# A change to a kernel

A Trainium2 kernel in raw Bass. Each change is traced through the code before it is run; then its result is given, and at the end why.

## The inputs

The reference program's inputs, by name, type and shape:

~~~text
x: float32 [8, 128, 128]
ctx_1024: float32 [8, 128, 128]
L0_attn_wq: float32 [1024, 128]
L0_attn_wk: float32 [1024, 128]
L0_attn_wv: float32 [1024, 128]
L0_attn_wo: float32 [128, 1024]
L0_xattn_Wq: float32 [128, 128]
L0_xattn_bq: float32 [128]
L0_xattn_Wk: float32 [128, 128]
L0_xattn_bk: float32 [128]
L0_xattn_Wv: float32 [128, 128]
L0_xattn_bv: float32 [128]
L0_ffn_Wg: float32 [128, 8]
L0_ffn_bg: float32 [8]
L0_ffn_We: float32 [128, 128]
L0_ffn_be: float32 [128]
L1_attn_W_attn: float32 [128, 384]
L1_attn_b_attn: float32 [384]
L1_attn_W_proj: float32 [128, 128]
L1_attn_b_proj: float32 [128]
L1_xattn_Wq: float32 [128, 128]
L1_xattn_Wk: float32 [128, 128]
L1_xattn_Wv: float32 [128, 128]
L1_ffn_w_gate: float32 [512, 128]
L1_ffn_w_up: float32 [512, 128]
L1_ffn_w_down: float32 [128, 512]
~~~

## The kernel

This version passes the check below. Parts that the changes do not touch are left out, as marked.

~~~python
from contextlib import ExitStack
import concourse.bass as bass
from concourse import mybir
ALU = mybir.AluOpType
ACT = mybir.ActivationFunctionType
F32 = mybir.dt.float32
F32R = mybir.dt.float32r
F16 = mybir.dt.float16
BF16 = mybir.dt.bfloat16
I32 = mybir.dt.int32
AX_X = mybir.AxisListType.X
P = 128
NB = 8
NTOK = NB * P
H = 16
DH0 = 64
G = 8
DH1 = 8
INNER = 512
NE = 8
NPAIR = NB // 2
TP = 2 * P
HP = 2 * H
QP = HP // 4
VW = 96
# ... lines 26 to 35 stand in the diff
TICKS0 = NQ + 3
T1 = NQ
GAP = 2
SCALE0 = DH0 ** -0.5
SCALE1 = DH1 ** -0.5
# ... lines 41 to 44 left out
NW = INNER * P
def decoder(nc, x_tok, x_T, ctx_T, wq0, wk0, wv0, wo0, xwq0, xbq0, xwk0, xbk0, xwv0, xbv0,
            wge, bge, wqk1, bqk1, wv1, bv1, wp1, bp1, xwq1, xwq1s, xwk1, xwk1s, xwv1,
            wgu, wdn, rot, decay, out):
    v_piece = nc.dram_tensor("v_piece", [NB, H, P, DH0], F32, kind="Internal").ap()
    k_piece = [nc.dram_tensor(f"k_piece{g}", [2, P, N[g] * P], F16, kind="Internal").ap() for g in MIDS]
    q_piece = [nc.dram_tensor(f"q_piece{g}", [3, P, N[g] * P], F16, kind="Internal").ap() for g in MIDS]
    with ExitStack() as ctx:
        def sb(name, shape, dt=F32):
            return ctx.enter_context(nc.sbuf_tensor(name, shape, dt))
        def sem(name):
            return ctx.enter_context(nc.semaphore(name))
        PS = ctx.enter_context(nc.psum_tensor("PS", [P, 8, 512], F32))
        xt = sb("xt", [P, NB, P])
        xT = sb("xT", [P, NTOK])
        cT = sb("cT", [P, NTOK])
# ... lines 61 to 68 left out
        V = sb("V", [P, 2, HP, VW])
        PT = sb("PT", [P, SLOTS_PT, 512])
        On = sb("On", [P, HP, DH0])
        OT = sb("OT", [P, 2, G, P])
        En = sb("En", [P, H, P], F16)
        rowmax = sb("rowmax", [P, P])
        MR = sb("MR", [P, 2, P], F16)
        ident = sb("ident", [P, P])
        ident_b = sb("ident_b", [P, P], BF16)
        maskq = sb("maskq", [P, P], BF16)
        maskk = sb("maskk", [P, P], BF16)
        res = sb("res", [P, NB, P])
# ... lines 81 to 97 left out
        wx1 = sb("wx1", [P, 5, P])
        rot_s = sb("rot_s", [P, 4, P])
        decay_s = sb("decay_s", [P, P])
        wgu_s = sb("wgu_s", [P, 2 * INNER])
        wdn_s = sb("wdn_s", [P, INNER])
# ... lines 103 to 109 stand in the diff
            return arena[:, i * n:(i + 1) * n]
        def flat(x):
            return x.rearrange("p a b -> p (a b)")
        KA = [part(0), part(3)]
        KB = [part(1), part(4)]
        QS = [part(2), part(5)]
        w0f, Vf, af = flat(w0[:]), V[:].rearrange("p a n c -> p (a n c)"), arena[:].bitcast(F32)
        ab = arena[:].bitcast(BF16)
        tB = w0f[:, 0:NTOK]
        mA, mC, kx0, vx0 = (w0f[:, NTOK + i * 512:NTOK + (i + 1) * 512] for i in range(4))
        stacks = [arena[:, 0:12288], arena[:, 12288:24576], Vf[:, 0:4096].bitcast(F16)]
        Kst, Qst = ([st.rearrange("p (i n t) -> p i n t", i=2, n=H)[:, i] for st in stacks] for i in range(2))
        VE = [af[:, 12288 + B0[g] * H * 32:12288 + (B0[g] + N[g]) * H * 32]
              for g in MIDS]
        o1 = Vf[:, 4096:5120].rearrange("p (i c) -> p i c", i=2)
# ... lines 125 to 148 stand in the diff
            return buf[:, n * P:(n + 1) * P]
        def by_column(buf, i):
            v = buf.rearrange("p (n a g t) -> p a g n t", a=2, g=G, t=8)
            return v[:, :, 2 * (i % 4):2 * (i % 4) + 2, :, :]
        def bank(i):
            return PS[:, i, :]
        named = {}
        def s(name):
            if name not in named:
                named[name] = sem(name)
# ... lines 159 to 165 stand in the diff
            banks = PJ[t % QP]
            return ((t // QP + 1, banks[k]),) if t < NQ - QP and k < len(banks) else ()
        def quad_bank(Q):
            return 3 if Q in (1, 3) else 2
        def z_max(b):
            return 4 * b - 3 if b else 0
        def z_out(o):
            return 4 * (o // 2) + 2 + o % 2 - (o // 2 == NB - 1)
# ... lines 174 to 187 stand in the diff
            F = 12 + 2 * N[g]
            steps = {"mid": (0, 2, 3, 4, 5, 6, 7, 8, 9, 11, 12, 13, 14, 15, 17, 18, 19, 20, 21),
                     "late": (0, 2, 3, 4, 6, 7, 9, 10, 11, *range(12, F + 1), F + 1, F + 3)}[kind]
            roots = {"mid": (0, 9, 15), "late": (0, 7, F + 1)}[kind]
            for i in steps:
                if kind == "late" and i == 12:
                    t, k = max((t, k), ffn_from)
                TICKS.setdefault((t, places[k]), []).append((kind, g, i))
                skip = 1 + (WAITS[kind] if i in roots and g in (0, 1, 3) else 0)
                if t >= TICKS0:
                    skip += SLACK[kind].get(i, 0)
                t, k = t + (k + skip) // len(places), (k + skip) % len(places)
                if i == F:
                    FFN_END[g] = t, k
            return t, k
        WAITS = {"mid": 2, "late": 3}
        SLACK = {"mid": {}, "late": {2: 1, 9: 1, 10: 3, 12: 2, 14: 2, 16: 2, 18: 2, 21: 14}}
        at = plan("mid", 0, 4 * LAST[0] + 6, 1, (0, 2))
# ... lines 206 to 212 stand in the diff
            for uses, at in ((q_use, 0), (k_use, 5)):
                for b in range(NB):
                    if 0 <= u - at - u1(b) < 4:
                        uses[b, u - at - u1(b)] = len(q_use) + len(k_use)
# ... lines 217 to 227 left out
        def _(sp):
            sp.dma_start(xT[:], x_T).then_inc(s("ld_x"), 16)
# ... lines 230 to 234 left out
            sp.dma_start(xt[:], x_tok).then_inc(s("ld_wo"), 16)
            sp.dma_start(cT[:], ctx_T).then_inc(s("ld_ctx"), 16)
            for dst, src in ((wx0[:, 0, :], xwq0), (wx0[:, 1, :], xwk0), (wx0[:, 2, :], xwv0),
# ... lines 238 to 241 left out
                sp.dma_start(dst, src).then_inc(s("ld_ctx"), 16)
            sp.dma_start(wgu_s[:], wgu).then_inc(s("ld_late"), 16)
            sp.dma_start(wdn_s[:], wdn).then_inc(s("ld_late"), 16)
            for dst, src in ((bvx0[:], xbv0.partition_broadcast(P)), (wge_s[:], wge),
# ... lines 246 to 249 left out
                sp.dma_start(dst, src).then_inc(s("ld_mid"), 16)
# ... lines 251 to 268 left out
            for h in MIDS:
                cols = slice(B0[h] * P, (B0[h] + N[h]) * P)
# ... lines 271 to 278 left out
                for r in range(2):
                    sp.dma_start(rows(Kst[h], r), k_piece[h].rearrange("i (d n) t -> (i d) (n t)", d=DH1))\
                        .then_inc(s(f"stack_in{h}"), 16)
                sp.wait_ge(s("q_out"), 48 * (h + 1))
                for r in range(2):
# ... lines 284 to 290 stand in the diff
        def tok(x, n=4):
            return x[:, 0:n * P].rearrange("p (b d) -> p b d", b=n)
        def tokens(x, g):
            return x[:, B0[g] * P:(B0[g] + N[g]) * P]
        def batches(x, g):
            return x[:, B0[g]:B0[g] + N[g]]
        def part_of(x, g):
            return x[:, 0:N[g] * P]
        @block.gpsimd
        def _(pool):
            step = [0]
            ts, tt = nc.gpsimd.tensor_scalar, nc.gpsimd.tensor_tensor
            def link(ins):
                step[0] += 1
                ins.then_inc(s("pool_step"), 1)
                pool.wait_ge(s("pool_step"), step[0])
# ... lines 307 to 346 left out
            def ternary(n):
                src, dst = ((wgu_s[:, 0:INNER], wgu_i[:, 0:INNER]),
# ... lines 349 to 351 left out
                ts(dst, src, MAGIC, None, ALU.subtract).then_inc(s("w_int"), 1)
# ... lines 353 to 379 left out
            def late(g, i):
# ... lines 381 to 393 left out
        def _(pe):
            mm, turn = nc.tensor.matmul, nc.tensor.transpose
            def tiles(g, dst, lhsT, rhs, shared=False):
                for b in range(N[g]):
                    c = slice(b * P, (b + 1) * P)
                    m = mm(dst[:, c], lhsT[:, c], rhs if shared else rhs[:, c], start=True, stop=True)
                return m
            def project(p, i):
                w, slot = i // 4, i % 2
                at = projected_at(p, i)
                if p == 0:
                    pe.wait_ge(s("hi"), 2 + i // 2 if i < 8 else 7)
# ... lines 406 to 410 left out
                if i >= 8:
# ... lines 412 to 415 left out
                    mm(bank(at), xh[:, x], w0h[:, 2, cols], start=False, stop=True).then_inc(s("proj_done"), 1)
                    return
                for gi in range(2):
                    g = slice((2 * (i % 4) + gi) * P, (2 * (i % 4) + gi + 1) * P)
                    dst = bank(at)[:, gi * TP:(gi + 1) * TP]
# ... lines 421 to 425 left out
            def scores_q(Q):
# ... lines 427 to 430 left out
                if Q >= 2:
                    pe.wait_ge(s("max_done"), Q if Q > AHEAD - 1 else Q - 1)
                for h in range(4):
                    n, dst = 4 * q + h, bank(quad_bank(Q))[:, h * P:(h + 1) * P]
# ... lines 435 to 437 left out
            def scores_k(Q):
                p, q, b = Q // QP, Q % QP, Q // 4
                if Q:
                    pe.wait_ge(s("exp_done"), Q)
# ... lines 442 to 444 left out
                for h in range(4):
                    n, dst = 4 * q + h, bank(3)[:, h * P:(h + 1) * P]
# ... lines 447 to 450 left out
            def weigh(Q):
                p, q = Q // QP, Q % QP
                pe.wait_ge(s("exp_done"), Q + 1)
                pe.wait_ge(*v_there(p, q))
                if Q:
                    pe.wait_ge(s("norm_done"), Q)
                else:
                    pe.wait_ge(s("v_ones"), 1)
                for j in range(2):
                    for a in range(2):
                        for h in range(2):
                            first, n = (2 * j + a) * VW, 2 * j + h
# ... lines 463 to 466 left out
            def turn_max(b):
# ... lines 468 to 473 left out
                turn(bank(5)[0:H, 0:P], rowmax[:, b * H:(b + 1) * H], ident[:]).then_inc(s("turn_done"), 1)
            def turn_out(o):
                pe.wait_ge(s("turn_free"), z_out(o))
                pe.wait_ge(s("norm_done"), 2 * o + 2)
                for r in range(4):
                    n = 8 * (o % 4) + 2 * r
                    m = turn(bank(5)[:, r * P:(r + 1) * P], On[:, n:n + 2, :], ident[:])
                m.then_inc(s("turn_done"), 1)
            def project_out(b):
# ... lines 483 to 485 left out
                for g in range(G):
                    m = mm(bank(5)[:, 0:P], OT[:, b % 2, g, :], wo[:, g, :], start=(g == 0), stop=(g == G - 1))
                m.then_inc(s("turn_done"), 1)
            def project_next(t, k):
                for p, i in next_projection(t, k):
                    project(p, i)
# ... lines 492 to 498 stand in the diff
                if i == 0:
                    if g == 0:
# ... lines 501 to 503 left out
                        pe.wait_ge(s("ve_done"), g)
                    mm(part_of(bank(6), g), wx0[:, 1, :], tokens(cT, g), start=True, stop=True).then_inc(s("pe_kx0"), 1)
# ... lines 506 to 512 stand in the diff
                    mm(part_of(bank(7), g), wx0[:, 0, :], tokens(xT, g), start=True, stop=True).then_inc(s("pe_q0"), 1)
                if i == 5:
                    pe.wait_ge(s("q0"), g + 1)
                    tiles(g, part_of(bank(6), g), part_of(mA, g), part_of(kx0, g)).then_inc(s("pe_s0"), 1)
                if i == 7:
                    pe.wait_ge(s("exp0"), g + 1)
                    for b in range(N[g]):
                        m = turn(part_of(bank(7), g)[:, b * P:(b + 1) * P], mC[:, b * P:(b + 1) * P], ident[:])
                    m.then_inc(s("pe_p0"), 1)
                if i == 8:
# ... lines 523 to 529 stand in the diff
                        pe.wait_ge(s("ld_mid"), 160)
                    for b in range(N[g]):
                        m = mm(bank(6 + b // 2)[:, (b % 2) * 256:(b % 2) * 256 + P + NE],
# ... lines 533 to 539 stand in the diff
                if i == 20:
                    mm(part_of(bank(6), g), w1[:, 0, :], tokens(xT, g), start=True, stop=True).then_inc(s("pe_q1a"), 1)
                if i == 21:
# ... lines 543 to 550 stand in the diff
                pe.wait_ge(s(f"stack_in{g}"), 64)
# ... lines 552 to 558 stand in the diff
                    n, part_ = 4 * q + h, dst[:, h * P:(h + 1) * P]
                    if of_keys:
                        mm(part_, K[:, n, t], Q[:, n, t], start=False, stop=False)
                        m = mm(part_, En[:, n, :], MR[:, b % 2, :], start=False, stop=(h == 3))
                    else:
                        m = mm(part_, Q[:, n, t], K[:, n, t], start=False, stop=(h == 3))
# ... lines 565 to 571 stand in the diff
                        pe.wait_ge(s("o1_out"), b)
                for r in range(4):
                    g = GROUP[b]
                    n = (b - B0[g]) * H + 4 * q + r
                    m = mm(bank(3)[32 * r:32 * r + 32, q * P:(q + 1) * P], VE[g][:, 32 * n:32 * n + 32],
                           PT[:, v % SLOTS_PT, r * P:(r + 1) * P], start=True, stop=True)
                m.then_inc(s("pv1_done"), 1)
            def scores(u):
                for b in range(NB):
                    if 0 <= u - u1(b) < 4:
# ... lines 582 to 588 stand in the diff
                                pe.wait_ge(s(read), outs)
                        if b:
                            pe.wait_ge(s("mr1_done"), b)
                        turn(bank(4)[0:H, 0:P], rowmax[:, b * H:(b + 1) * H], ident[:])\
                            .then_inc(s("pe_mt1"), 1)
                for b in range(NB):
                    if 5 <= u - u1(b) < 9:
                        scores1(k_use[b, u - u1(b) - 5], b, u - u1(b) - 5, True)
            def outputs(u):
                for b in range(NB):
                    if 6 <= u - u1(b) < 10:
                        weigh1(b, u - u1(b) - 6)
                for b in range(NB):
                    steps = out_step(b, u)
                    if steps:
                        pe.wait_ge(s("mr1_done"), len([c for c in range(NB) if u1(c) + 4 <= u]))
                    if 0 in steps:
                        pe.wait_ge(s("o1_out"), b + 1)
                        if b:
                            pe.wait_ge(s("res1_done"), b)
                        for q in range(4):
                            m = turn(bank(4)[:, q * P:(q + 1) * P], o1[:, b % 2, q * P:(q + 1) * P], ident[:])
                        m.then_inc(s("pe_ot1"), 1)
                    if 1 in steps:
                        pe.wait_ge(s("on1_done"), b + 1)
                        turn(bank(4)[:, 0:P], On1, ident[:]).then_inc(s("pe_on1"), 1)
                    if 2 in steps:
                        pe.wait_ge(s("onT1_done"), b + 1)
                        mm(bank(4)[:, P:2 * P], OnT1, wp1_s[:], start=True, stop=True).then_inc(s("pe_y1"), 1)
            def late(g, i):
                if i == 0:
                    if g == LATES[0]:
                        pe.wait_ge(s("turn_free"), 8 * NPAIR)
# ... lines 622 to 657 stand in the diff
                            pe.wait_ge(s("h_done"), before[-1] + 1)
                        for k in range(2):
                            m = mm(bank(gate_bank(b) + k), x5T[g][:, (b - B0[g]) * P:(b - B0[g] + 1) * P],
                                   wgu_i[:, k * INNER:(k + 1) * INNER], start=True, stop=True)
                        m.then_inc(s("pe_gu"), 1)
# ... lines 663 to 679 stand in the diff
                for kind, g, i in TICKS.get((t, k), ()):
                    (mid if kind == "mid" else late)(g, i)
# ... lines 682 to 684 left out
            for Q in range(AHEAD):
                scores_q(Q)
# ... lines 687 to 722 left out
        def _(act):
            fn = nc.scalar.activation
            act.wait_ge(s("ld_x"), 16)
            fn(xh[:], xT[:], ACT.Copy).then_inc(s("hi"), 1)
            for w in range(3):
                for j in range(2):
                    act.wait_ge(s(("ld_wk", "ld_wq", "ld_wv")[w] + str(j)), 16)
                    cols = slice(512 * j, 512 * j + 512)
                    fn(w0h[:, w, cols], w0[:, w, cols], ACT.Copy).then_inc(s("hi"), 1)
            def empty_projection(p, i):
                at = projected_at(p, i)
                src = bank(at).rearrange("p (g n t) -> p g n t", g=2, t=8)
                act.wait_ge(s("proj_done"), NPROJ * p + i + 1)
                if i < 8:
                    if p >= 2:
                        act.wait_ge(s("sk_done"), QP * (p - 1))
                    dst = by_column((KA, QS)[i // 4][p % 2][0:64, :], i)
# ... lines 740 to 742 left out
                else:
# ... lines 744 to 746 left out
                    fn(v_half(h)[:, (i % 2) * 512:(i % 2) * 512 + 512], bank(at), ACT.Copy)\
                        .then_inc(s("vn_in") if p == 0 else pj_free[i % 2], 1)
            def exp0(Q):
                act.wait_ge(s("sk_done"), Q + 1)
                if Q >= SLOTS_PT:
                    act.wait_ge(s("pv_done"), Q - SLOTS_PT + 1)
                fn(PT[:, Q % SLOTS_PT, :], bank(3), ACT.Exp, scale=SCALE0).then_inc(s("exp_done"), 1)
            def empty_next(t, k):
                for p, i in next_projection(t, k):
# ... lines 756 to 767 stand in the diff
                    fn(part_of(kx0, g), part_of(bank(6), g), ACT.Identity, bias=bx0[:, 1:2]).then_inc(s("kx0"), 1)
                    act.wait_ge(s("pe_vx0"), g + 1)
                    fn(part_of(vx0, g), part_of(bank(7), g), ACT.Copy).then_inc(s("vx0"), 1)
# ... lines 771 to 777 stand in the diff
                if i == 6:
                    act.wait_ge(s("sub0"), g + 1)
                    fn(part_of(mC, g), part_of(mC, g), ACT.Exp, scale=SCALEX).then_inc(s("exp0"), 1)
                if i == 7:
                    act.wait_ge(s("pe_p0"), g + 1)
                    fn(part_of(mA, g), part_of(bank(7), g), ACT.Copy).then_inc(s("p0T"), 1)
# ... lines 784 to 797 stand in the diff
                        act.wait_ge(s("v_out0"), 16 * NPAIR)
                        act.wait_ge(s("v_out1"), 16 * NPAIR)
                    fn(tokens(kph, g), part_of(bank(7), g), ACT.Identity, bias=b1[:, 1:2]).then_inc(s("kp_hi"), 1)
                if i == 20:
                    act.wait_ge(s("pe_q1a"), g + 1)
                    fn(tokens(qph, g), part_of(bank(6), g), ACT.Identity, bias=b1[:, 0:1]).then_inc(s("qp_hi"), 1)
            def scores(u):
                for b in range(NB):
                    if 5 <= u - u1(b) < 9:
                        q = u - u1(b) - 5
                        v, w = 4 * b + q, k_use[b, q]
# ... lines 809 to 816 stand in the diff
                        act.wait_ge(s("pe_on1"), b + 1)
                        fn(OnT1, bank(4)[:, 0:P], ACT.Copy).then_inc(s("onT1_done"), 1)
                    if u - u1(b) == 9:
                        act.wait_ge(s("pv1_done"), 4 * b + 4)
                        if b >= 2:
# ... lines 822 to 839 stand in the diff
                        act.wait_ge(s("gu_scale"), g - 2)
                    for b in gates_at(g, j):
# ... lines 842 to 844 left out
                        fn(th[g][:, b % 2, :], bank(gate_bank(b)), ACT.Silu if g == LATES[-1] else ACT.Tanh,
                           scale=sm8[:, 4, b:b + 1])\
                            .then_inc(s("tanh"), 1)
                    if j:
                        b = B0[g] + j - 1
# ... lines 850 to 856 stand in the diff
                    fn(hb[g][:, b % 2, :], hb[g][:, b % 2, :], ACT.Copy, bias=MAGIC,
                       scale=hs[:, 2 * (g - 3) + b % 2, 2:3]).then_inc(s("h_round"), 1)
                if i == 15 + 2 * N[g]:
                    normalise(g, 2)
            def run(t, k):
                for kind, g, i in TICKS.get((t, k), ()):
                    (mid if kind == "mid" else late)(g, i)
# ... lines 864 to 884 left out
        def _(dve):
            step = [0]
            V_ = nc.vector
            tt, ts, stt = V_.tensor_tensor, V_.tensor_scalar, V_.scalar_tensor_tensor
            def link(ins):
                step[0] += 1
                ins.then_inc(s("dve_step"), 1)
                dve.wait_ge(s("dve_step"), step[0])
            def over(x, n, width):
                return x.unsqueeze(1).broadcast_to([P, n, width])
            def across(x, n, width):
                return x.unsqueeze(2).broadcast_to([P, n, width])
            dve.wait_ge(s("hi"), 1)
            tt(xl[:], xT[:], xh[:].bitcast(F32), ALU.subtract).then_inc(s("lo"), 1)
            for w in range(3):
                for j in range(2):
                    cols = slice(512 * j, 512 * j + 512)
                    dve.wait_ge(s("hi"), 2 * w + j + 2)
# ... lines 903 to 911 left out
            def maxima(Q):
                dve.wait_ge(s("sq_done"), Q + 1)
                V_.reduce_max(rowmax[:, 4 * Q:4 * Q + 4], tok(bank(quad_bank(Q))), AX_X)\
                    .then_inc(s("max_done"), 1)
            def negated_maxima(event, count, src, b, done):
                dve.wait_ge(s(event), count)
                link(ts(MR[0:H, b % 2, :], src[0:H, 0:P], -1.0, None, ALU.mult))
                stt(MR[32:32 + H, b % 2, :], src[0:H, 0:P], -1.0, MR[0:H, b % 2, :],
                    ALU.mult, ALU.subtract).then_inc(s(done), 1)
# ... lines 921 to 926 left out
            def normalize(Q):
                n = 4 * (Q % QP)
                o = bank(4)[:, 0:4 * VW].rearrange("p (n d) -> p n d", n=4)
                dve.wait_ge(s("pv_done"), Q + 1)
                if Q >= QP:
                    dve.wait_ge(s("turn_done"), z_out((Q - QP) // 2) + 1)
# ... lines 933 to 935 left out
            def place_out(o):
# ... lines 937 to 939 left out
                dst = OT[:, b % 2, :, :].rearrange("p g (m t) -> p m g t", t=8)
                if b >= 2 and o % 2 == 0:
                    dve.wait_ge(s("turn_done"), z_y(b - 2) + 1)
                V_.tensor_copy(dst[:, 8 * (o % 2):8 * (o % 2) + 8], src).then_inc(s("turn_free"), 1)
            def add_out(b):
# ... lines 945 to 947 left out
                tt(res[:, b, :], bank(5)[:, 0:P], xt[:, b, :], ALU.add).then_inc(s("turn_free"), 1)
# ... lines 949 to 952 left out
            def moments(g, k, *last):
                if last:
                    dve.wait_ge(*last)
                for b in range(B0[g], B0[g] + N[g]):
                    m = V_.bn_stats(stats[:, b, :], res[:, b, :])
                link(m)
                for b in range(B0[g], B0[g] + N[g]):
# ... lines 960 to 969 stand in the diff
                    moments(g, 0, s("turn_free"), z_y(LAST[g]) + 1)
                if i == 5:
                    dve.wait_ge(s("pe_s0"), g + 1)
                    link(V_.reduce_max(sm8[:, 0, hb4], tok(part_of(bank(6), g), N[g]), AX_X))
                    tt(tok(part_of(mC, g), N[g]), tok(part_of(bank(6), g), N[g]), across(sm8[:, 0, hb4], N[g], P), ALU.subtract).then_inc(s("sub0"), 1)
                if i == 7:
                    dve.wait_ge(s("exp0"), g + 1)
                    link(V_.reduce_sum(sm8[:, 1, hb4], tok(part_of(mC, g), N[g]), AX_X))
                    link(V_.reciprocal(sm8[:, 2, hb4], sm8[:, 1, hb4]))
                if i == 8:
                    dve.wait_ge(s("x1b"), g + 1)
                    dve.wait_ge(s("pe_o0"), g + 1)
                    for j in range(N[g]):
                        b = B0[g] + j
# ... lines 984 to 988 left out
                if i == 13:
# ... lines 990 to 996 left out
                    tt(l4, l4, across(sm8[:, 0, hb4], N[g], NE), ALU.subtract).then_inc(s("gate_sub"), 1)
# ... lines 998 to 1012 left out
                if i == 20:
                    dve.wait_ge(s("qp_hi"), g + 1)
                    stt(tokens(qpl, g), part_of(bank(6), g), b1[:, 0:1], tokens(qph, g), ALU.add, ALU.subtract)\
                        .then_inc(s("qp_lo"), 1)
                if i == 21:
                    dve.wait_ge(s("ve_ones"), 1)
                    dve.wait_ge(s("pe_v1a"), g + 1)
                    tt(VE[g].rearrange("p (b n c) -> p b n c", b=N[g], n=H)[:, :, :, 0:DH1],
                       part_of(bank(7), g).rearrange("p (b n c) -> p b n c", b=N[g], n=H),
                       bv1_s[:].rearrange("p (n c) -> p n c", n=H).unsqueeze(1).broadcast_to([P, N[g], H, DH1]),
                       ALU.add).then_inc(s("ve_done"), 1)
            def scores(u):
                for b in range(NB):
                    if 0 <= u - u1(b) < 4:
# ... lines 1027 to 1034 stand in the diff
                        negated_maxima("pe_mt1", b + 1, bank(4), b, "mr1_done")
            def outputs(u):
                for b in range(NB):
                    if 0 in out_step(b, u):
                        o = bank(4).rearrange("p (n c) -> p n c", n=H)
                        dve.wait_ge(s("pe_ot1"), b + 1)
                        link(V_.reciprocal(rec[:, b % 2, :], o[:, :, DH1]))
                        if b:
                            dve.wait_ge(s("pe_on1"), b)
                        tt(On1.rearrange("p (n c) -> p n c", n=H), o[:, :, 0:DH1],
                           across(rec[:, b % 2, :], H, DH1), ALU.mult).then_inc(s("on1_done"), 1)
                    if 2 in out_step(b, u):
                        dve.wait_ge(s("x3b"), GROUP[b] + 1)
                        dve.wait_ge(s("pe_y1"), b + 1)
# ... lines 1049 to 1055 stand in the diff
                if g != LATES[-1]:
                    link(stt(h, silu, 1.0, bank(gate_bank(b)), ALU.add, ALU.mult))
                    silu = h
                stt(h, bank(gate_bank(b) + 1), sm8[:, 5, b:b + 1], silu, ALU.mult, ALU.mult)\
                    .then_inc(s("h_done"), 1)
                dve.wait_ge(s("h_done"), b + 1)
                link(V_.tensor_reduce(sc[:, 0:1], h, AX_X, ALU.max, apply_absolute_value=True))
# ... lines 1063 to 1069 stand in the diff
                    dve.wait_ge(s("pe_hT"), b - 1)
                ts(hi[g][:, b % 2, :], h, MAGIC + 127.0, MAGIC, ALU.min, ALU.subtract).then_inc(s("h_int"), 1)
# ... lines 1072 to 1100 stand in the diff
                        dve.wait_ge(*normalised(g, 1, j))
                    link(V_.tensor_reduce(sm8[:, 0, hb4], batches(xt, g), AX_X, ALU.max,
                                          apply_absolute_value=True))
                    link(ts(sm8[:, 1, hb4], sm8[:, 0, hb4], 1e-5, 1.0 / 127.0, ALU.max, ALU.mult))
                    link(V_.reciprocal(sm8[:, 2, hb4], sm8[:, 1, hb4]))
                    for j in range(N[g]):
                        b = B0[g] + j
                        m = ts(x5r[g][:, j * P:(j + 1) * P], xt[:, b, :], sm8[:, 2, b:b + 1], MAGIC,
                               ALU.mult, ALU.add)
                    link(m)
                    ts(part_of(x5q[g], g), part_of(x5r[g], g), MAGIC + 127.0, MAGIC, ALU.min, ALU.subtract).then_inc(s("x5q"), 1)
                    last = g == LATES[-1]
                    link(ts(sm8[:, 4, hb4], sm8[:, 1, hb4], wscl[:, 0:1], 1.0 if last else 0.5, ALU.mult, ALU.mult))
# ... lines 1114 to 1138 left out
            for t in range(TICKS0):
# ... lines 1140 to 1150 left out
                if t == 2:
                    dve.wait_ge(s("pe_wsum"), 1)
                    link(ts(wscl[:, 0:3], bank(6)[:, 0:3], 1.0 / NW, 1e-5, ALU.mult, ALU.max))
                    V_.reciprocal(wscl[:, 4:7], wscl[:, 0:3]).then_inc(s("w_scale"), 1)
# ... lines 1155 to 1175 left out
def kernel(**inputs):
# ... lines 1177 to 1187 left out
    scale = base[None, :] ** (pos / f32(512.0))[:, None]
# ... lines 1189 to 1196 left out
    ahead = pos[None, :] - pos[:, None]
# ... lines 1198 to 1226 left out
~~~

## The check

Each version is built for the chip and then run in the instruction-level simulator with its race detector on. The run must end, and the outputs must be finite and agree with the reference within bounds. A version can fail by a data race, a semaphore race, a deadlock, NaN or inf, wrong values, a read of memory that it has not written, or a refusal by the build. The simulator fills memory that was never written with NaN and refuses most reads of bytes that still belong to an earlier tile.

## Change 1, to the kernel above

~~~diff
--- before.py
+++ after.py
@@ -26,10 +26,10 @@
 VN_COLS = DH0 + 4
 NPROJ = 12
 SLOTS_PT = 3
-N = (3, 3, 2, 4, 4)
-B0 = (0, 3, 6, 0, 4)
+N = (3, 3, 2, 4, 2, 2)
+B0 = (0, 3, 6, 0, 4, 6)
 LAST = tuple(b + n - 1 for b, n in zip(B0, N))
-MIDS, LATES = (0, 1, 2), (3, 4)
+MIDS, LATES = (0, 1, 2), (3, 4, 5)
 GROUP = tuple(g for g in MIDS for _ in range(N[g]))
 NQ = NPAIR * QP
 AHEAD = 5
@@ -103,7 +103,7 @@
         wabs = sb("wabs", [P, 4])
         wscl = sb("wscl", [P, 8])
         ones = sb("ones", [P, P])
-        hs = sb("hs", [P, 4, 4])
+        hs = sb("hs", [P, 6, 4])
         sm8 = sb("sm8", [P, 8, NB])
         lgt = sb("lgt", [P, NB, NE])
         def part(i, n=4096):
@@ -125,24 +125,32 @@
         On1, OnT1 = Vf[:, 5120:5120 + P], Vf[:, 5120 + P:5120 + 2 * P]
         VNh = VN[:].bitcast(F16)
         kph, kpl, qph, qpl = (VNh[:, i * NTOK:(i + 1) * NTOK] for i in range(4))
-        def two(first, offset, n, where=af):
-            return dict(zip(LATES, (where[:, x + first:x + first + n] for x in (0, offset))))
-        def ring(both):
-            return {g: x.rearrange("p (i c) -> p i c", i=2) for g, x in both.items()}
-        lA, lC, lD, lE = (dict(zip(LATES, (x, Vf[:, i * 512:(i + 1) * 512])))
+        Onf, OTf = flat(On[:]), OT[:].rearrange("p b g c -> p (b g c)")
+        Onb, wgub = Onf.bitcast(BF16), wgu_s[:].bitcast(BF16)
+        def three(first, offset, n, own, where=af):
+            return {3: where[:, first:first + n], 4: own, 5: where[:, offset + first:offset + first + n]}
+        def ring(sets):
+            return {g: x.rearrange("p (i c) -> p i c", i=2) for g, x in sets.items()}
+        lA, lC, lD, lE = ({3: x, 4: Onf[:, i * TP:(i + 1) * TP], 5: Vf[:, i * 512:(i + 1) * 512]}
                           for i, x in enumerate((mA, mC, kx0, vx0)))
-        kx1, vx1, x5r = (two(i * 512, 6144, 512) for i in range(3))
-        hb, th = (ring(two(1536 + i * 1024, 6144, 1024)) for i in range(2))
-        x5q, x5T = (two(7168 + i * 512, 12288, 512, ab) for i in range(2))
-        hi, hT = (ring(two(8192 + i * 1024, 12288, 1024, ab)) for i in range(2))
-        LBANKS = {3: (5, 6, 7), 4: (4, 0, 1)}
+        kx1, vx1, x5r = (three(i * 512, 6144, 512, Onf[:, (4 + i) * TP:(5 + i) * TP]) for i in range(3))
+        hb, th = (ring(three(1536 + i * 1024, 6144, 1024, OTf[:, i * 1024:(i + 1) * 1024])) for i in range(2))
+        x5q, x5T = (three(7168 + i * 512, 12288, 512, Onb[:, 14 * TP + i * TP:14 * TP + (i + 1) * TP], ab)
+                    for i in range(2))
+        hi, hT = (ring(three(8192 + i * 1024, 12288, 1024, wgub[:, i * 1024:(i + 1) * 1024], ab))
+                  for i in range(2))
+        LTILES = {3: (PS[:, 5, :], PS[:, 6, :], PS[:, 7, :]),
+                  4: (PS[:, 2, 0:TP], PS[:, 2, 0:TP], PS[:, 2, TP:2 * TP]),
+                  5: (PS[:, 4, 0:TP], PS[:, 3, 0:TP], PS[:, 3, TP:2 * TP])}
+        def late_of(b):
+            return LATES[(b >= B0[4]) + (b >= B0[5])]
         def gate_bank(b):
-            return 6 if b < B0[-1] else 2 * (b % 2)
+            return 0 if b in (4, 6) else 6
         def gates_at(g, j):
-            ahead = int(g == LATES[-1])
+            ahead = int(g != LATES[0])
             return [B0[g] + k for k in (range(ahead + 1) if j == 0 else (j + ahead,)) if k < N[g]]
-        def down_bank(b):
-            return LBANKS[LATES[b >= B0[-1]]][0]
+        def down_tile(b):
+            return LTILES[late_of(b)][0]
         wob = flat(wo[:]).bitcast(BF16)
         wgu_i, wdn_i = wob[:, 0:2 * INNER], wob[:, 2 * INNER:3 * INNER]
         def head(buf, n):
@@ -159,7 +167,7 @@
             return named[name]
         qk_in = [sem("qk_in0"), sem("qk_in1")]
         pj_free = [sem("pj_free0"), sem("pj_free1")]
-        s1_free = [sem(f"s1_free{i}") for i in range(3)]
+        s1_free = [sem(f"s1_free{i}") for i in range(2)]
         block = ctx.enter_context(nc.Block())
         PJ = ((0, 1, 2), (3, 4, 5), (6, 7), (8,), (9,), (10,), (11,), ())
         def next_projection(t, k):
@@ -174,14 +182,14 @@
         def z_y(b):
             return 4 * b + 4 - (b == NB - 1)
         def u1(b):
-            return 4 * b + (GAP if b >= B0[-1] else 0)
+            return 4 * b + (GAP if b >= B0[LATES[1]] else 0)
         def out_step(b, u):
             i = u - u1(b) - 10
             return (0, 1, 2) if i == 0 and b == NB - 1 else (i,) if 0 <= i <= 2 and b < NB - 1 else ()
         def normalised(g, k, j):
             if g != LATES[-1]:
                 return s(f"xn{g}"), N[g] * k + j + 1
-            return (s("xn4"), 2 * k + j + 1) if j < 2 else (s("xn4_dve"), 2 * k + j - 1)
+            return (s("xn5"), k + 1) if j == 0 else (s("xn5_dve"), k + 1)
         FFN_END = {}
         TICKS = {}
         def plan(kind, g, t, k, places, ffn_from=(0, 0)):
@@ -206,7 +214,9 @@
         at = plan("mid", 1, *max((at[0] + 1, 0), (4 * LAST[1] + 7, 0)), (0, 1, 2))
         at = plan("mid", 2, *max((at[0] + 1, 0), (4 * LAST[2] + 7, 0)), (1,))
         at = plan("late", 3, *max(at, (T1 + u1(LAST[3]) + 13, 0)), (0, 1))
-        at = max(at, plan("late", 4, T1 + u1(LAST[4]) + 11, 0, (0, 1), FFN_END[3]))
+        after1 = T1 + u1(NB - 1) + 11, 0
+        at = max(at, plan("late", 4, T1 + u1(LAST[4]) + 13, 0, (0, 1), max(FFN_END[3], after1)))
+        at = max(at, plan("late", 5, *after1, (0, 1), FFN_END[4]))
         TICKS1 = at[0] + 1 - T1
         q_use, k_use = {}, {}
         for u in range(TICKS1):
@@ -284,7 +294,7 @@
                     sp.dma_start(rows(Qst[h], r), q_piece[h][r:r + 2].rearrange("i (d n) t -> (i d) (n t)", d=DH1))\
                         .then_inc(s(f"stack_in{h}"), 16)
             for b in range(NB):
-                g = LATES[b >= B0[-1]]
+                g = late_of(b)
                 sp.wait_ge(*normalised(g, 2, b - B0[g]))
                 sp.dma_start(out[b], xt[:, b, :]).then_inc(s("out_sem"), 16)
             sp.wait_ge(s("out_sem"), 16 * NB)
@@ -492,7 +502,7 @@
             def turn_x(g, k, at):
                 for b in range(N[g]):
                     pe.wait_ge(*normalised(g, k, b))
-                    m = turn(bank(at)[:, b * P:(b + 1) * P], xt[:, B0[g] + b, :], ident[:])
+                    m = turn(at[:, b * P:(b + 1) * P], xt[:, B0[g] + b, :], ident[:])
                 m.then_inc(s(f"pe_x{g}"), 1)
                 return
             def mid(g, i):
@@ -506,7 +516,7 @@
                     tiles(g, part_of(bank(7), g), tokens(cT, g), wx0[:, 2, :], True).then_inc(s("pe_vx0"), 1)
                 if i == 3:
                     pe.wait_ge(s("kx0"), g + 1)
-                    turn_x(g, 0, 6)
+                    turn_x(g, 0, bank(6))
                 if i == 4:
                     pe.wait_ge(s("vx0"), g + 1)
                     pe.wait_ge(s(f"xT{g}"), 1)
@@ -523,7 +533,7 @@
                     pe.wait_ge(s("p0T"), g + 1)
                     tiles(g, part_of(bank(6), g), part_of(mA, g), part_of(vx0, g)).then_inc(s("pe_o0"), 1)
                 if i == 12:
-                    turn_x(g, 1, 7)
+                    turn_x(g, 1, bank(7))
                 if i == 13:
                     pe.wait_ge(s(f"xT{g}"), 2)
                     if g == 0:
@@ -533,7 +543,7 @@
                                tokens(xT, g)[:, b * P:(b + 1) * P], wge_s[:], start=True, stop=True)
                     m.then_inc(s("pe_ffn"), 1)
                 if i == 18:
-                    turn_x(g, 2, 6)
+                    turn_x(g, 2, bank(6))
                 if i == 19:
                     pe.wait_ge(s(f"xT{g}"), 3)
                     mm(part_of(bank(7), g), w1[:, 1, :], tokens(xT, g), start=True, stop=True).then_inc(s("pe_k1a"), 1)
@@ -543,8 +553,8 @@
                     pe.wait_ge(s("kp_lo"), g + 1)
                     tiles(g, part_of(bank(7), g), tokens(xT, g), w1[:, 2, :], True).then_inc(s("pe_v1a"), 1)
             def scores1(w, b, q, of_keys):
-                if w >= 3:
-                    pe.wait_ge(s1_free[w % 3], w // 3)
+                if w >= 2:
+                    pe.wait_ge(s1_free[w % 2], w // 2)
                 else:
                     pe.wait_ge(s("max_done"), NQ)
                 g = GROUP[b]
@@ -552,7 +562,7 @@
                 if of_keys:
                     pe.wait_ge(s("mr1_done"), b + 1)
                 t = slice((b - B0[g]) * P, (b - B0[g] + 1) * P)
-                K, Q, dst = Kst[g], Qst[g], bank(w % 3)
+                K, Q, dst = Kst[g], Qst[g], bank(w % 2)
                 mm(dst, ident_b[:], (maskk if of_keys else maskq)[:].unsqueeze(1).broadcast_to([P, 4, P]),
                    start=True, stop=False)
                 for h in range(4):
@@ -565,7 +575,7 @@
                 m.then_inc(s("scores1_done"), 1)
             def weigh1(b, q):
                 v, w = 4 * b + q, k_use[b, q]
-                pe.wait_ge(s1_free[w % 3], w // 3 + 1)
+                pe.wait_ge(s1_free[w % 2], w // 2 + 1)
                 if q == 0:
                     pe.wait_ge(s("ve_done"), GROUP[b] + 1)
                     if b:
@@ -582,7 +592,7 @@
                         scores1(q_use[b, u - u1(b)], b, u - u1(b), False)
                     if u - u1(b) == 4:
                         w = q_use[b, 3]
-                        pe.wait_ge(s1_free[w % 3], w // 3 + 1)
+                        pe.wait_ge(s1_free[w % 2], w // 2 + 1)
                         for at, read in ((10, "on1_done"), (11, "onT1_done"), (12, "res1_done")):
                             outs = len([c for c in range(NB) if u1(c) + at < u])
                             if outs:
@@ -622,36 +632,41 @@
                         pe.wait_ge(s("qp_lo"), 3)
                         pe.wait_ge(s("ve_done"), 3)
                     else:
-                        pe.wait_ge(s("res1_done"), NB)
-                    mm(part_of(bank(LBANKS[g][1]), g), wx1[:, 2, :], tokens(cT, g), start=True, stop=True)
-                    mm(part_of(bank(LBANKS[g][2]), g), wx1[:, 3, :], tokens(cT, g), start=True, stop=True).then_inc(s("pe_k1"), 1)
-                    tiles(g, part_of(bank(LBANKS[g][0]), g), tokens(cT, g), wx1[:, 4, :], True).then_inc(s("pe_vx1"), 1)
+                        pe.wait_ge(s("res1_done"), B0[g] + N[g])
+                    mm(part_of(LTILES[g][1], g), wx1[:, 2, :], tokens(cT, g), start=True, stop=True)
+                    mm(part_of(LTILES[g][2], g), wx1[:, 3, :], tokens(cT, g), start=True, stop=True).then_inc(s("pe_k1"), 1)
+                if i == (2 if g == LATES[1] else 0):
+                    if g == LATES[1]:
+                        pe.wait_ge(s("k1_mul"), g - 2)
+                    tiles(g, part_of(LTILES[g][0], g), tokens(cT, g), wx1[:, 4, :], True).then_inc(s("pe_vx1"), 1)
                 if i == 3:
                     pe.wait_ge(s("vx1"), g - 2)
-                    turn_x(g, 0, LBANKS[g][0])
+                    turn_x(g, 0, LTILES[g][0])
                 if i == 4:
                     pe.wait_ge(s("k1_mul"), g - 2)
                     pe.wait_ge(s(f"xT{g}"), 1)
-                    mm(part_of(bank(LBANKS[g][1]), g), wx1[:, 0, :], tokens(xT, g), start=True, stop=True)
-                    mm(part_of(bank(LBANKS[g][2]), g), wx1[:, 1, :], tokens(xT, g), start=True, stop=True).then_inc(s("pe_q"), 1)
+                    mm(part_of(LTILES[g][1], g), wx1[:, 0, :], tokens(xT, g), start=True, stop=True)
+                    mm(part_of(LTILES[g][2], g), wx1[:, 1, :], tokens(xT, g), start=True, stop=True).then_inc(s("pe_q"), 1)
                 if i == 6:
                     pe.wait_ge(s("k1_rot"), g - 2)
                     pe.wait_ge(s("q_rot"), g - 2)
-                    tiles(g, part_of(bank(LBANKS[g][0]), g), part_of(kx1[g], g), part_of(lA[g], g)).then_inc(s("pe_sx1"), 1)
+                    tiles(g, part_of(LTILES[g][0], g), part_of(kx1[g], g), part_of(lA[g], g)).then_inc(s("pe_sx1"), 1)
                 if i == 7:
                     pe.wait_ge(s("sx1"), g - 2)
-                    tiles(g, part_of(bank(LBANKS[g][1]), g), part_of(lD[g], g), part_of(vx1[g], g)).then_inc(s("pe_ox1"), 1)
+                    tiles(g, part_of(LTILES[g][1], g), part_of(lD[g], g), part_of(vx1[g], g)).then_inc(s("pe_ox1"), 1)
                 if i == 11:
                     pe.wait_ge(s("x5q"), g - 2)
                     for b in range(N[g]):
                         c = slice(b * P, (b + 1) * P)
-                        m = turn(bank(LBANKS[g][0]).bitcast(BF16)[:, c], x5q[g][:, c], ident_b[:])
+                        m = turn(LTILES[g][0].bitcast(BF16)[:, c], x5q[g][:, c], ident_b[:])
                     m.then_inc(s("pe_x5T"), 1)
                 if 12 <= i <= 12 + 2 * N[g] and i % 2 == 0:
                     j = i // 2 - 6
                     if j == 0:
                         pe.wait_ge(s("x5T"), g - 2)
                         pe.wait_ge(s("w_int"), 3)
+                    if g == LATES[1] and j == 0:
+                        pe.wait_ge(s("res1_done"), NB)
                     for b in gates_at(g, j):
                         before = [c for c in range(b) if gate_bank(c) == gate_bank(b)]
                         if before:
@@ -663,17 +678,17 @@
                     if j:
                         down(B0[g] + j - 1)
             def down(b):
-                g = LATES[b >= B0[-1]]
+                g = late_of(b)
                 pe.wait_ge(s("h_int"), b + 1)
                 if b:
                     pe.wait_ge(s("res_f1"), b)
                 for c in range(4):
-                    m = turn(bank(down_bank(b)).bitcast(BF16)[:, c * P:(c + 1) * P],
+                    m = turn(down_tile(b).bitcast(BF16)[:, c * P:(c + 1) * P],
                              hi[g][:, b % 2, c * P:(c + 1) * P], ident_b[:])
                 m.then_inc(s("pe_hT"), 1)
                 pe.wait_ge(s("hT"), b + 1)
                 for c in range(4):
-                    m = mm(bank(down_bank(b))[:, 0:P], hT[g][:, b % 2, c * P:(c + 1) * P],
+                    m = mm(down_tile(b)[:, 0:P], hT[g][:, b % 2, c * P:(c + 1) * P],
                            wdn_i[:, c * P:(c + 1) * P], start=(c == 0), stop=(c == 3))
                 m.then_inc(s("pe_down"), 1)
             def run(t, k):
@@ -756,12 +771,12 @@
                     empty_projection(p, i)
             def normalise(g, k):
                 act.wait_ge(s(f"rstd{g}"), k + 1)
-                for b in range(B0[g], B0[g] + (2 if g == LATES[-1] else N[g])):
+                for b in range(B0[g], B0[g] + (1 if g == LATES[-1] else N[g])):
                     fn(xt[:, b, :], res[:, b, :], ACT.Identity, bias=shift[:, b:b + 1],
                        scale=rstd[:, b:b + 1]).then_inc(s(f"xn{g}"), 1)
             def copy_x(g, k, at):
                 act.wait_ge(s(f"pe_x{g}"), k + 1)
-                fn(tokens(xT, g), part_of(bank(at), g), ACT.Copy).then_inc(s(f"xT{g}"), 1)
+                fn(tokens(xT, g), part_of(at, g), ACT.Copy).then_inc(s(f"xT{g}"), 1)
             def mid(g, i):
                 if i == 0:
                     act.wait_ge(s("pe_kx0"), g + 1)
@@ -771,7 +786,7 @@
                 if i == 2:
                     normalise(g, 0)
                 if i == 3:
-                    copy_x(g, 0, 6)
+                    copy_x(g, 0, bank(6))
                 if i == 4:
                     act.wait_ge(s("pe_q0"), g + 1)
                     fn(part_of(mA, g), part_of(bank(7), g), ACT.Identity, bias=bx0[:, 0:1]).then_inc(s("q0"), 1)
@@ -784,14 +799,14 @@
                 if i == 11:
                     normalise(g, 1)
                 if i == 12:
-                    copy_x(g, 1, 7)
+                    copy_x(g, 1, bank(7))
                 if i == 14:
                     act.wait_ge(s("gate_sub"), g + 1)
                     fn(batches(lgt, g), batches(lgt, g), ACT.Exp).then_inc(s("gate_exp"), 1)
                 if i == 17:
                     normalise(g, 2)
                 if i == 18:
-                    copy_x(g, 2, 6)
+                    copy_x(g, 2, bank(6))
                 if i == 19:
                     act.wait_ge(s("pe_k1a"), g + 1)
                     if g == 0:
@@ -809,8 +824,8 @@
                         act.wait_ge(s("scores1_done"), w + 1)
                         if v >= SLOTS_PT:
                             act.wait_ge(s("pv1_done"), v - SLOTS_PT + 1)
-                        fn(PT[:, v % SLOTS_PT, :], bank(w % 3), ACT.Exp, scale=SCALE1)\
-                            .then_inc(s1_free[w % 3], 1)
+                        fn(PT[:, v % SLOTS_PT, :], bank(w % 2), ACT.Exp, scale=SCALE1)\
+                            .then_inc(s1_free[w % 2], 1)
             def outputs(u):
                 for b in range(NB):
                     if 1 in out_step(b, u):
@@ -822,18 +837,18 @@
                             act.wait_ge(s("pe_ot1"), b - 1)
                         fn(o1[:, b % 2, :], bank(3), ACT.Copy).then_inc(s("o1_out"), 1)
             def late(g, i):
-                if i == 0:
+                if i == (2 if g == LATES[1] else 0):
                     act.wait_ge(s("pe_vx1"), g - 2)
-                    fn(part_of(vx1[g], g), part_of(bank(LBANKS[g][0]), g), ACT.Copy).then_inc(s("vx1"), 1)
+                    fn(part_of(vx1[g], g), part_of(LTILES[g][0], g), ACT.Copy).then_inc(s("vx1"), 1)
                 if i == 2:
                     normalise(g, 0)
                 if i == 3:
-                    copy_x(g, 0, LBANKS[g][0])
+                    copy_x(g, 0, LTILES[g][0])
                 if i == 9:
                     normalise(g, 1)
                 if i == 11:
                     act.wait_ge(s("pe_x5T"), g - 2)
-                    fn(part_of(x5T[g], g), bank(LBANKS[g][0]).bitcast(BF16)[:, 0:N[g] * P], ACT.Copy).then_inc(s("x5T"), 1)
+                    fn(part_of(x5T[g], g), LTILES[g][0].bitcast(BF16)[:, 0:N[g] * P], ACT.Copy).then_inc(s("x5T"), 1)
                 if 12 <= i <= 12 + 2 * N[g] and i % 2 == 0:
                     j = i // 2 - 6
                     if j == 0:
@@ -850,7 +865,7 @@
                         act.wait_ge(s("pe_hT"), b + 1)
                         if b >= 2:
                             act.wait_ge(s("pe_down"), b - 1)
-                        fn(hT[g][:, b % 2, :], bank(LBANKS[g][0]).bitcast(BF16)[:, 0:INNER], ACT.Copy).then_inc(s("hT"), 1)
+                        fn(hT[g][:, b % 2, :], LTILES[g][0].bitcast(BF16)[:, 0:INNER], ACT.Copy).then_inc(s("hT"), 1)
                 if 13 <= i < 12 + 2 * N[g] and i % 2:
                     b = B0[g] + (i - 13) // 2
                     act.wait_ge(s("h_scale"), b + 1)
@@ -960,10 +975,10 @@
                     m = V_.bn_aggr(mv[:, b, :], stats[:, b, :])
                 m.then_inc(s(f"moments{g}"), 1)
                 if g == LATES[-1]:
-                    dve.wait_ge(s("rstd4"), k + 1)
-                    for b in range(B0[g] + 2, B0[g] + 4):
+                    dve.wait_ge(s("rstd5"), k + 1)
+                    for b in range(B0[g] + 1, B0[g] + N[g]):
                         ts(xt[:, b, :], res[:, b, :], mv[:, b, 0:1], rstd[:, b:b + 1], ALU.subtract, ALU.mult)\
-                            .then_inc(s("xn4_dve"), 1)
+                            .then_inc(s("xn5_dve"), 1)
             def mid(g, i):
                 hb4 = slice(B0[g], B0[g] + N[g])
                 if i == 0:
@@ -1027,8 +1042,8 @@
                         q = u - u1(b)
                         w = q_use[b, q]
                         dve.wait_ge(s("scores1_done"), w + 1)
-                        V_.reduce_max(rowmax[:, b * H + 4 * q:b * H + 4 * q + 4], tok(bank(w % 3)), AX_X)\
-                            .then_inc(s1_free[w % 3], 1)
+                        V_.reduce_max(rowmax[:, b * H + 4 * q:b * H + 4 * q + 4], tok(bank(w % 2)), AX_X)\
+                            .then_inc(s1_free[w % 2], 1)
                     if u - u1(b) == 4:
                         if b >= 2:
                             dve.wait_ge(s("scores1_done"), k_use[b - 2, 3] + 1)
@@ -1049,7 +1064,7 @@
                         tt(res[:, b, :], bank(4)[:, P:2 * P], tB[:, b * P:(b + 1) * P], ALU.add)\
                             .then_inc(s("res1_done"), 1)
             def hidden_product(b):
-                g = LATES[b >= B0[-1]]
+                g = late_of(b)
                 h, sc = hb[g][:, b % 2, :], hs[:, 2 * (g - 3) + b % 2, :]
                 dve.wait_ge(s("tanh"), b + 1)
                 silu = th[g][:, b % 2, :]
@@ -1063,7 +1078,7 @@
                 link(ts(sc[:, 1:2], sc[:, 0:1], 1e-5, 1.0 / 127.0, ALU.max, ALU.mult))
                 V_.reciprocal(sc[:, 2:3], sc[:, 1:2]).then_inc(s("h_scale"), 1)
             def hidden_whole(b):
-                g = LATES[b >= B0[-1]]
+                g = late_of(b)
                 h, sc = hb[g][:, b % 2, :], hs[:, 2 * (g - 3) + b % 2, :]
                 dve.wait_ge(s("h_round"), b + 1)
                 if b >= 2:
@@ -1072,29 +1087,29 @@
                 link(ts(sm8[:, 6, b:b + 1], sc[:, 1:2], wscl[:, 2:3], None, ALU.mult))
             def add_down(b):
                 dve.wait_ge(s("pe_down"), b + 1)
-                stt(res[:, b, :], bank(down_bank(b))[:, 0:P], sm8[:, 6, b:b + 1], xt[:, b, :],
+                stt(res[:, b, :], down_tile(b)[:, 0:P], sm8[:, 6, b:b + 1], xt[:, b, :],
                     ALU.mult, ALU.add).then_inc(s("res_f1"), 1)
             def late(g, i):
                 hb4 = slice(B0[g], B0[g] + N[g])
                 if i == 0:
                     moments(g, 0, s("res1_done"), B0[g] + N[g])
                     dve.wait_ge(s("pe_k1"), g - 2)
-                    tt(tok(part_of(lD[g], g), N[g]), tok(part_of(bank(LBANKS[g][1]), g), N[g]), over(rot_s[:, 2, :], N[g], P), ALU.mult)
-                    tt(tok(part_of(lC[g], g), N[g]), tok(part_of(bank(LBANKS[g][2]), g), N[g]), over(rot_s[:, 3, :], N[g], P), ALU.mult).then_inc(s("k1_mul"), 1)
+                    tt(tok(part_of(lD[g], g), N[g]), tok(part_of(LTILES[g][1], g), N[g]), over(rot_s[:, 2, :], N[g], P), ALU.mult)
+                    tt(tok(part_of(lC[g], g), N[g]), tok(part_of(LTILES[g][2], g), N[g]), over(rot_s[:, 3, :], N[g], P), ALU.mult).then_inc(s("k1_mul"), 1)
                     dve.wait_ge(s("k1_mul"), g - 2)
                     tt(part_of(kx1[g], g), part_of(lD[g], g), part_of(lC[g], g), ALU.add).then_inc(s("k1_rot"), 1)
                 if i == 4:
                     dve.wait_ge(s("pe_q"), g - 2)
-                    tt(tok(part_of(lA[g], g), N[g]), tok(part_of(bank(LBANKS[g][1]), g), N[g]), over(rot_s[:, 0, :], N[g], P), ALU.mult)
-                    tt(tok(part_of(lE[g], g), N[g]), tok(part_of(bank(LBANKS[g][2]), g), N[g]), over(rot_s[:, 1, :], N[g], P), ALU.mult).then_inc(s("q_mul"), 1)
+                    tt(tok(part_of(lA[g], g), N[g]), tok(part_of(LTILES[g][1], g), N[g]), over(rot_s[:, 0, :], N[g], P), ALU.mult)
+                    tt(tok(part_of(lE[g], g), N[g]), tok(part_of(LTILES[g][2], g), N[g]), over(rot_s[:, 1, :], N[g], P), ALU.mult).then_inc(s("q_mul"), 1)
                     dve.wait_ge(s("q_mul"), g - 2)
                     tt(part_of(lA[g], g), part_of(lA[g], g), part_of(lE[g], g), ALU.add).then_inc(s("q_rot"), 1)
                 if i == 6:
                     dve.wait_ge(s("pe_sx1"), g - 2)
-                    tt(tok(part_of(lD[g], g), N[g]), tok(part_of(bank(LBANKS[g][0]), g), N[g]), over(decay_s[:], N[g], P), ALU.mult).then_inc(s("sx1"), 1)
+                    tt(tok(part_of(lD[g], g), N[g]), tok(part_of(LTILES[g][0], g), N[g]), over(decay_s[:], N[g], P), ALU.mult).then_inc(s("sx1"), 1)
                 if i == 7:
                     dve.wait_ge(s("pe_ox1"), g - 2)
-                    link(tt(batches(res, g), tok(part_of(bank(LBANKS[g][1]), g), N[g]), batches(xt, g), ALU.add))
+                    link(tt(batches(res, g), tok(part_of(LTILES[g][1], g), N[g]), batches(xt, g), ALU.add))
                     moments(g, 1)
                 if i == 10:
                     for j in range(N[g]):
~~~

### Trace

1. The diff, hunk by hunk.
- Constants: LATES = (3,4,5), N[4]=N[5]=2, B0[4]=4, B0[5]=6; `hs` grows to 6 rows.
- Buffers: group 4 gets lA/lC/lD/lE, kx1, vx1, x5r, x5q, x5T in `On`, hb/th in `OT`, hi/hT in `wgu_s`. Group 5 inherits the old group 4's places.
- `LTILES`: group 3 uses banks 5,6,7; group 4 uses bank 2 (tiles 0 and 1 are the same columns 0:256); group 5 uses bank 4 0:256 and both halves of bank 3.
- `gate_bank`: 0 for b=4,6, else 6. `gates_at` runs one ahead for groups 4 and 5.
- `s1_free` and score banks go from mod 3 to mod 2.
- `u1` keeps its threshold 4. `normalised` uses xn5 and xn5_dve.
- Plan: late 4 starts at T1+u1(5)+13, late 5 at T1+u1(7)+11.
- Late PE step 0 waits `res1_done >= B0[g]+N[g]`. Group 4's V projection moves to step 2 behind `k1_mul`; its gates wait `res1_done >= NB`.
- ACT normalises one batch of group 5, DVE the other. The rest renames banks to tiles.

2. Space in the reused buffers. `On` is 32×64 = 2048 fp32, TP = 256. lA..lE take 0:1024, kx1/vx1/x5r 1024:1792. `Onb` offset 14·256 = 3584 bf16 is fp32 1792; x5q 3584:3840, x5T 3840:4096, ending exactly at the tensor's end. `OT` is 2048 fp32: hb 0:1024, th 1024:2048. `wgub` is 2048 bf16: hi and hT 1024 each. `hs` index 2(g−3)+b%2 reaches 5 of 6 rows. All slices are disjoint and in range.

3. Are the old tenants of these buffers finished? PE's late 3 step 0 waits `turn_free >= 8*NPAIR` = 32 = z_y(7)+1, which follows the last `turn_out` and `project_out`. Group 4's first write to `On` is DVE behind `pe_k1 >= 2`, later on PE. hb and th follow `pe_gu`. `wgu_s` is read by `ternary`, which increments `w_int`; PE waits `w_int >= 3` before gates, and hi[4] is written after tanh, h_done and h_round. Ordered.

4. Score banks mod 2. Use w writes bank w%2 after `s1_free[w%2] >= w//2`. For w=2 this is 1, the reader of w=0; for w=5 it is `s1_free[1] >= 2`, uses 1 and 3; for w=63, 31. Each use has one reader incrementing once. Readers alternate between DVE and ACT, but use w+2 cannot be written until use w has been read, so the count is unambiguous. `weigh1` waits w//2+1, its own reader. Within a tick PE issues the max turn, q scores, then k scores; each wait names a lower w whose reader needs only `scores1_done` and older `pv1_done` counts. No cycle. Bank 2 is thereby free of scores when group 4 starts.

5. Schedule in numbers. NQ = 32 = T1, TICKS0 = 35; u1(3)=12, u1(5)=22, u1(7)=30. Late 3 starts no earlier than t=57, late 4 at 67, late 5 at (73,0). With two places per tick, group 4 (WAITS not applied, g=4): step 0 (67,0), 2 (67,1), 3 (68,1), 4 (69,0), 6 (69,1), 7 (70,0), 9 (70,1), 10 (71,1), 11 (73,1). Group 3 from (57,0): step 11 at (66,1), 12 (67,0), 14 (69,0), 16 (71,0), 18 (73,0), 20 (74,1) = FFN_END[3]. Group 4's step 12 lands at (74,1), appended after group 3's step 20; F=16 at (78,1). Group 5: 0 (73,0), 2 (73,1), 3 (74,1), 4 (75,0), 11 (79,1), 12 (80,0). A later `at` from mid 2 shifts group 3 and, through `ffn_from`, the FFNs after it. Shared counters waited as `g - 2` (pe_k1, k1_mul, vx1, x5q, pe_x5T) are incremented in group order 3,4,5 on one engine each.

6. Group 4's aliased tile, bank 2 columns 0:256. Step 0: PE writes both halves and increments `pe_k1`; DVE reads both and increments `k1_mul` to 2. Step 2: PE waits `k1_mul >= 2`, writes V, ACT copies, `vx1`=2. Step 3 waits `vx1`, turns; ACT copies, `xT4`=1. Step 4 waits `xT4 >= 1`. Step 6 waits `q_rot`, which follows `q_mul`. Step 7 waits `sx1`, the DVE read of the same columns. Step 11 waits `x5q`, issued on DVE after the linked step 7 read. `down(4)` follows `x5T >= 2`; its matmul waits `hT`; `down(5)` waits `res_f1 >= 5`. Every hand-over has a wait. On ACT, the step 2 copy precedes `normalise(4,0)`; `k1_mul` needs only `res1_done >= 6` and `pe_k1`, so nothing cycles.

7. Group 5's banks 3 and 4 against attention 1. PE waits `res1_done >= 8`. That follows pe_y1, onT1_done, pe_on1, on1_done, pe_ot1 and `o1_out >= 8`, so ACT's last read of bank 3 and all reads of bank 4 are done. Step 4 rewrites bank 3 after `k1_mul >= 3`; step 7 after `sx1`, behind `q_rot`. Step 6 writes bank 4 after `xT5 >= 1` from step 4. `res1_done` reaches 8 at u=40, t=72, before (73,0). Banks 3 and 4 hold no gates and no other group's tile.

8. Gate banks. b=4 uses banks 0,1: `before` is empty, and `res1_done >= NB` covers the last score reads. b=5 uses 6,7 and waits `h_done >= 4` (b=3). b=6 waits `h_done >= 5`, b=7 waits `h_done >= 6`. Group 3's step 7 read of bank 6 precedes `x5T`. DVE reads of gate banks end with the `h_done` instruction, the earlier `stt` being linked. `gates_at(4,0)` = [4,5], `gates_at(4,1)` and `(4,2)` are empty; likewise [6,7]. ACT's tanh wait on `pe_gu` and DVE's calls of `hidden_product` are left out. If `hidden_product(3)` sits no later than group 3's step 19, at (74,0), it precedes the wait at (74,1). th ring slots are 0 and 1 per group, written once each for groups 4 and 5.

9. Cross-group FFN waits. `down(4)` waits `res_f1 >= 4`, from group 3's step 20. `hidden_whole(4)` waits `pe_hT >= 3`, `hidden_whole(6)` `>= 5`, both already issued. ACT's `pe_down >= b-1` likewise. `gu_scale >= g-2`: group 4's step 10 at (71,1) follows group 3's. sm8 columns differ by batch.

10. Group 5 normalisation. ACT handles b=6 once per k, so xn5 = k+1; DVE handles b=7, xn5_dve = k+1. `normalised(5,k,j)` matches, including the output DMAs at k=2 (value 3). Group 4 now has ACT doing two batches: xn4 = 2k+j+1, final 5 and 6. The tanh path for group 4 pairs `g != LATES[-1]` in `hidden_product` with the 0.5 scale and `ACT.Tanh`. Pool's `late(g, i)`, which should produce `rstd5`, is left out, as is its loop bound.

11. Operand legality. `LTILES[g][0].bitcast(BF16)` on 256 fp32 columns gives 512 bf16: enough for `0:INNER` and four 128-column turns. The Trainium skill's page "PSUM — Partial Sum Buffer" states that a `first_mm` clears the bits of the whole bank; among the late groups' tiles the only open group in bank 2 or 4 is the down matmul, whose four parts are issued consecutively. It also warns of same-bank access by two engines; steps 6 and 7 show one engine at a time.

12. Weighing. No printed line yields a race, cycle or count mismatch. The riskiest new access is group 4's V projection overwriting bank 2 columns 0:256, closed by `pe.wait_ge(s("k1_mul"), g - 2)`. Remaining risk lies in the omitted pool and FFN lines. The forecast is a pass.

Verdict before the run: it passes the check (chance of passing: 66 in 100).

### Result

The version passed the check. It also gave the right result on a Trainium2 chip.

## Why change 1 passed

A near version failed with a data race:

~~~text
PsumBankConflict: PSUM bank conflict (core 0): PE WRITE(PS) and the earlier Activation READ(PS) both use PSUM bank 5, partitions 0-31, and nothing orders them: the earlier instruction is Activation instruction #236 and engine PE is only synchronized with Activation instructions through #235.
Prior Instruction I-3831 : ACT Activation wait:S[pe_x4]>=1 out=[dt.float32@xT_set+512:[[1024, 128], [1, 256]]] in=[dt.float32@PS_set+2816:[[4096, 128], [1, 256]], 0, 1, 0] func=ActivationFunctionType.Copy  update:S[xT4]++1
[cut]
~~~

From that version to this one:

~~~diff
--- before.py
+++ after.py
@@ -141,5 +141,5 @@
                   for i in range(2))
         LTILES = {3: (PS[:, 5, :], PS[:, 6, :], PS[:, 7, :]),
-                  4: (PS[:, 5, TP:2 * TP], PS[:, 2, 0:TP], PS[:, 2, TP:2 * TP]),
+                  4: (PS[:, 2, 0:TP], PS[:, 2, 0:TP], PS[:, 2, TP:2 * TP]),
                   5: (PS[:, 4, 0:TP], PS[:, 3, 0:TP], PS[:, 3, TP:2 * TP])}
         def late_of(b):
@@ -636,4 +636,7 @@
                     mm(part_of(LTILES[g][1], g), wx1[:, 2, :], tokens(cT, g), start=True, stop=True)
                     mm(part_of(LTILES[g][2], g), wx1[:, 3, :], tokens(cT, g), start=True, stop=True).then_inc(s("pe_k1"), 1)
+                if i == (2 if g == LATES[1] else 0):
+                    if g == LATES[1]:
+                        pe.wait_ge(s("k1_mul"), g - 2)
                     tiles(g, part_of(LTILES[g][0], g), tokens(cT, g), wx1[:, 4, :], True).then_inc(s("pe_vx1"), 1)
                 if i == 3:
@@ -835,5 +838,5 @@
                         fn(o1[:, b % 2, :], bank(3), ACT.Copy).then_inc(s("o1_out"), 1)
             def late(g, i):
-                if i == 0:
+                if i == (2 if g == LATES[1] else 0):
                     act.wait_ge(s("pe_vx1"), g - 2)
                     fn(part_of(vx1[g], g), part_of(LTILES[g][0], g), ACT.Copy).then_inc(s("vx1"), 1)
~~~

The tightest place is where group 4's first tile lives, since groups 3 and 4 run side by side. The Trainium skill's page "PSUM — Partial Sum Buffer" gives the rule: engines must be ordered by bank × quadrant, and disjoint columns of one bank still collide (error 1004, wrong reads).

The near version put that tile at `PS[:, 5, TP:2 * TP]`, in group 3's bank. The message shows ACT's `copy_x(4, 0, ...)`: it waits `pe_x4 >= 1` and reads offset 2816 = 5·512+256. The PE write is cut. It is likely a group 3 write in `down`, which waits on `h_int`, `res_f1` and `hT`, not `xT4`. The passing kernel needed no such wait, because `LBANKS` gave bank 5 to group 3 and bank 4 to group 4.

This version uses `PS[:, 2, 0:TP]`. Bank 2 is free once scores use `w % 2`, and among the late groups only group 4 touches it. The tile now aliases tile 1, so the V projection moves to step 2 behind `pe.wait_ge(s("k1_mul"), g - 2)`, which follows DVE's reads of both halves. ACT's copy moves with it. A version with the alias but without that wait was not run.

The trace in hindsight. Steps 4 and 6 decided it: bank 2 is free of scores, and each hand-over inside it has a wait. Step 12 named the `k1_mul` wait, but the trace never said that leaving bank 5 to group 3 is what the alias buys.

Step 5 is false at "20 (74,1) = FFN_END[3]" and in the ticks that rest on it, because it counts 1, not the `SLACK` of 2, after group 3's step 18 and drops the advance made before `FFN_END` is set. Group 3's step 19 is at (74,1), its step 20 at (75,0), and `FFN_END[3]` is (75,1). Group 4's step 12 then lands at (75,1) and its step 16 at (79,1), so `FFN_END[4]` is (81,0) and group 5's step 12 is at (81,0), not (80,0). Step 8 carries the error: group 3's step 19 is at (74,1) and the wait at (75,1). The order that the trace drew from these ticks still holds.

Steps 8, 9 and 10 rested on left-out lines (the `hidden_product` and `add_down` calls, `gu_scale`, Pool's `late` producing `rstd5`). The pass settles those doubts.

To carry over. When a pipeline group is split so that two groups overlap in time, check each new PSUM tile by bank, not by column range. A bank shared across groups needs every two accesses by different engines to one quadrant of it ordered, directly or through another engine's waits, and tiles aliased within one group need a wait at each hand-over.
